# A change to a kernel

A Trainium2 kernel in raw Bass. Each change is traced through the code before it is run; then its result is given, and at the end why.

## The kernel

This version passes the check below. Parts that the changes do not touch are left out, as marked.

~~~python
from contextlib import ExitStack
import numpy as np
import concourse.bass as bass
import concourse.mybir as mybir
F32 = mybir.dt.float32
I32 = mybir.dt.int32
U32 = mybir.dt.uint32
ALU = mybir.AluOpType
ACT = mybir.ActivationFunctionType
AX = mybir.AxisListType
N = 3125
P = 125
NT = N // P
D = 256
DK = D // 128
LANES = 128
GROUP = 8
STEP = 2 * GROUP
RING = 4
QUADS = 2 * RING
E_MAIN = 50000
E_GAT = 32768
CHUNK = 4 * P
FULL = N // CHUNK
CHUNKS = [(c * CHUNK, min(CHUNK, N - c * CHUNK)) for c in range(FULL + 1)]
ROUND = 12582912.0
EPS = 1e-5
BIG = 1e30
def edge_tiles(edges):
    most = (edges + NT * (LANES - 1)) // LANES
# ... lines 31 to 44 stand in the diff
    def __init__(self, eng, sem):
        self.eng, self.sem, self.n, self.turn = eng, sem, 0, 0
    def done(self, ins):
        ins.then_inc(self.sem, 1)
        self.n += 1
    def then(self, ins):
        self.done(ins)
        self.eng.wait_ge(self.sem, self.turn + self.n)
    def enter(self, i, each):
        self.first, self.each, self.turn = self.n, each, i * each
    def leave(self, turns):
        assert self.n == self.first + self.each, (self.n - self.first, self.each)
        self.n, self.turn = self.first + self.each * turns, 0
class PoolDma:
    def __init__(self, nc, ctx):
        self.sems = [ctx.enter_context(nc.semaphore(f"pool_dma{h}")) for h in range(RING)]
        self.base = [0] * RING
    def wait(self, eng, h, dmas):
        eng.wait_ge(self.sems[h], dmas * 16 + self.base[h])
    def finished(self, h, dmas):
        self.base[h] += 16 * dmas
class Phase:
    cleared = []
    def __init__(self, nc, name):
        self.nc, self.name, self.ctx = nc, name, ExitStack()
        self.sems = []
# ... lines 71 to 81 left out
    def sem(self, name):
        self.sems.append(self.nc.alloc_semaphore(f"{self.name}_{name}"))
        return self.sems[-1]
    def psum(self, name, shape):
        return self.ctx.enter_context(self.nc.psum_tensor(f"{self.name}_{name}", shape, F32))
    def block(self):
        return self.ctx.enter_context(self.nc.Block())
class Arena:
    def __init__(self, tensor, at, end=ARENA):
        self.t, self.at, self.end = tensor, at, end
# ... lines 92 to 103 left out
def over(ap, n):
    return ap.unsqueeze(2).to_broadcast([ap.shape[0], ap.shape[1], n])
def across(ap, n):
    return ap.unsqueeze(1).to_broadcast([ap.shape[0], n, ap.shape[1]])
def constants(nc, ctx, arena):
    def sb(name, shape):
        return ctx.enter_context(nc.sbuf_tensor(name, shape, F32))[:, :]
# ... lines 111 to 115 left out
        "after": sb("after", [LANES, LANES]),
        "lane": sb("lane", [LANES, LANES]),
# ... lines 118 to 123 left out
    with Phase(nc, "const") as ph:
        s = ph.sem("set")
        block = ph.block()
        @block.gpsimd
        def _(pool):
# ... lines 129 to 133 left out
            pool.iota(c["tile_i"], pattern=[[1, T_MAIN]], base=0, channel_multiplier=0).then_inc(s, 1)
# ... lines 135 to 143 left out
        @block.vector
        def _(dve):
            dve.wait_ge(s, 5)
# ... lines 147 to 164 stand in the diff
    count = a.take(NT)
# ... lines 166 to 177 stand in the diff
        counted = ph.sem("counted")
# ... lines 179 to 187 stand in the diff
        def _(sp):
            view = lambda v: v.rearrange("(p i) -> p i", p=parts)
            sp.dma_start(key_i, view(key)).then_inc(loaded, 16)
            sp.dma_start(oth_i, view(other)).then_inc(loaded, 16)
            if weight is not None:
                sp.dma_start(wgt, view(weight)).then_inc(loaded, 16)
            sp.wait_ge(padded, 1)
            sp.dma_start(table.rearrange("(p t) c -> p (t c)", p=LANES),
                         pads.rearrange("p t c -> p (t c)")).then_inc(table_clear, 16)
            sp.wait_ge(table_clear, 16)
        @block.vector
        def _(dve):
# ... lines 200 to 204 left out
            dve.wait_ge(loaded, 32 if weight is None else 48)
# ... lines 206 to 230 left out
            each = 2
# ... lines 232 to 239 left out
            dve.tensor_copy(slot_i, slot_f).then_inc(slots_ready, 1)
# ... lines 241 to 246 left out
                st.then(dve.tensor_scalar(out, place_f[0:rows], float(NT - 1), scale, ALU.min, ALU.mult))
        @block.tensor
        def _(pe):
# ... lines 250 to 281 stand in the diff
        block = ph.block()
        @block.sync
        def _(sp):
            for view, table in loads:
                sp.dma_start(view, table.rearrange("(t p) c -> p t c", p=LANES)).then_inc(s, 16)
            sp.wait_ge(s, 16 * len(loads))
def graph_sum(nc, name, c, arena, rows, rec, places, acc, tiles, weighted, degree=None, places_all=None):
    a = Arena(arena, TMP_AT, REC_AT)
    msg = a.take(RING, GROUP, D)
    hot = a.take(RING, GROUP, P)
    idx = a.take(RING, GROUP, dtype=I32)
    mark = a.take(tiles) if degree is not None else None
    bodies = tiles // (RING * GROUP)
    with Phase(nc, name) as ph:
        turns = ph.sem("pool_turns")
        idx_ready = [ph.sem(f"idx_ready{h}") for h in range(RING)]
        gathered = c["pool_dma"]
        hot_ready = [ph.sem(f"hot_ready{h}") for h in range(RING)]
        summed = ph.sem("quads_summed")
        freed = ph.sem("psum_freed")
        step = ph.sem("dve_step")
        ps = ph.psum("sum", [LANES, 2, 4, D])
        ps_deg = ph.psum("deg", [LANES, 512]) if degree is not None else None
        block = ph.block()
        @block.scalar
        def _(act):
            with act.Fori(0, bodies) as i:
                for h in range(RING):
                    act.wait_ge(summed, i * QUADS + (2 * h + 2))
                    act.copy(idx[:, h, :], rec[:, bass.ds((i * RING + h) * GROUP, GROUP), 0].bitcast(I32))\
                       .then_inc(idx_ready[h], 1)
# ... lines 313 to 324 left out
        def _(pe):
            pe.sem_inc(summed, QUADS)
            with pe.Fori(0, bodies) as i:
                for h in range(RING):
                    pe.wait_ge(hot_ready[h], i + 1)
                    gathered.wait(pe, h, i * GROUP + GROUP)
                    for q in range(2):
                        pe.wait_ge(freed, i * QUADS + (2 * h + q + 1))
# ... lines 333 to 340 left out
                        last.then_inc(summed, 1)
        for h in range(RING):
            gathered.finished(h, GROUP * bodies)
        @block.vector
        def _(dve):
# ... lines 346 to 374 stand in the diff
                    st.then(dve.tensor_scalar(mark[0:P], places_all, c["lane"][0:P, bass.ds(b, 1)], None,
                                              ALU.is_equal))
                    st.then(dve.scalar_tensor_tensor(mark[0:P], mark[0:P], 1.0, ps_deg[0:P, 0:tiles], ALU.mult,
                                                     ALU.mult, accum_out=degree[:, bass.ds(b, 1)]))
                st.leave(NT)
OUT_BANKS = 4
def quads():
# ... lines 382 to 388 stand in the diff
        quad_ready = ph.sem("quad_ready")
        transposed = ph.sem("transposed")
        copied = ph.sem("copied")
        stored = ph.sem("stored")
        asked = ph.sem("root_asked")
# ... lines 394 to 399 stand in the diff
                sp.dma_start(to, of).then_inc(loaded, 16)
            if table is not None:
                rows = table.rearrange("(t p) d -> p t d", p=P)
                for q, (t, n) in enumerate(quads()):
                    sp.wait_ge(quad_ready, q + 1)
                    sp.dma_start(rows[:, t:t + n, :], y[:, t:t + n, :]).then_inc(stored, 16)
                sp.wait_ge(stored, 16 * len(quads()))
        @block.vector
        def _(dve):
            st = Steps(dve, step)
            if loads:
                dve.wait_ge(loaded, 16 * len(loads))
            prepare(dve, st, quad_ready, asked, rooted)
# ... lines 413 to 425 left out
        def _(act):
            if roots is not None:
                act.wait_ge(asked, 1)
                act.activation(roots, roots, ACT.Sqrt).then_inc(rooted, 1)
            for q, (t, n) in enumerate(quads()):
                for k in range(DK):
                    u = DK * q + k
                    act.wait_ge(transposed, u + 1)
                    act.copy(yt[:, k, t * P:(t + n) * P], ps[:, u % 8, 0:n * P]).then_inc(copied, 1)
def row_statistics(dve, st, x, stats, mean, root, spare):
    with dve.Fori(0, NT) as t:
        dve.bn_stats(stats[:, bass.ds(t, 1), :].rearrange("p a b -> p (a b)"),
                     x[:, bass.ds(t, 1), :].rearrange("p a b -> p (a b)")).then_inc(st.sem, 1)
# ... lines 439 to 443 left out
    st.then(dve.tensor_tensor(spare, stats[:, :, 1], mean, ALU.subtract))
    st.then(dve.tensor_tensor(spare, spare, spare, ALU.mult))
# ... lines 446 to 452 stand in the diff
    def prepare(dve, st, quad_ready, asked, rooted):
        row_statistics(dve, st, x, stats, mean, root, spare).then_inc(asked, 1)
        dve.wait_ge(rooted, 1)
        st.then(dve.reciprocal(root, root))
        for t, n in quads():
# ... lines 458 to 465 stand in the diff
        multiplied = ph.sem("multiplied")
        written = ph.sem("written")
        free = ph.sem("psum_free")
# ... lines 469 to 474 stand in the diff
                sp.dma_start(w, w_dram.rearrange("(k p) f -> p k f", p=LANES)).then_inc(loaded, 16)
        @block.tensor
        def _(pe):
            pe.wait_ge(loaded, 16 * len(products) + 16)
            def chunk(n, at, cols):
                for fo in range(m):
                    pe.wait_ge(free, n * m + (fo + 1))
                    parts = [(rhs, w, k) for rhs, w, _ in products for k in range(w.shape[1])]
# ... lines 483 to 490 left out
        def _(act):
            with nc.allow_non_contiguous_dma(reason="a column of biases"):
                act.dma_start(bias[0], bias[1].rearrange("(m p) -> p m", p=LANES)).then_inc(loaded, 16)
            act.wait_ge(loaded, 16 * len(products) + 16)
            act.sem_inc(free, m)
            def chunk(n, at, cols):
                for fo in range(m):
                    act.wait_ge(multiplied, n * m + (fo + 1))
                    act.activation(out[:, fo, bass.ds(at, cols)], ps[:, fo, 0:cols], func,
                                   bias=bias[0][:, fo:fo + 1]).then_inc(free, 1)
# ... lines 501 to 504 left out
        def _(dve):
            if stats is None:
                return
            def chunk(n, at, cols):
                for fo in range(m):
                    dve.wait_ge(free, n * m + (m + fo + 1))
                    dve.bn_stats(stats[:, fo, bass.ds(n * 6, 6)], out[:, fo, bass.ds(at, cols)])
# ... lines 512 to 518 stand in the diff
    e = a.take(2, N)
    with Phase(nc, name) as ph:
        loaded = ph.sem("loaded")
        step = ph.sem("dve_step")
        asked = ph.sem("root_asked")
        rooted = ph.sem("root_ready")
        scaled = ph.sem("scale_ready")
        act_step = ph.sem("act_step")
# ... lines 527 to 532 stand in the diff
                sp.dma_start(g, gamma.rearrange("(m p) -> p m", p=LANES)).then_inc(loaded, 16)
                sp.dma_start(b, beta.rearrange("(m p) -> p m", p=LANES)).then_inc(loaded, 16)
        @block.vector
        def _(dve):
# ... lines 537 to 547 left out
            for f in range(m):
                dve.wait_ge(split, f + 1)
                st.then(dve.tensor_scalar(e[:, f % 2, :], e[:, f % 2, :], 1.0, -1.0, ALU.min, ALU.add))
                dve.tensor_tensor(h[:, f, :], h[:, f, :], e[:, f % 2, :], ALU.add).then_inc(freed, 1)
        @block.scalar
        def _(act):
# ... lines 554 to 556 left out
            for f in range(m):
                if f >= 2:
                    act.wait_ge(freed, f - 1)
                act.activation(e[:, f % 2, :], h[:, f, :], ACT.Exp, bias=shift[:, f:f + 1],
                               scale=scale[:, f:f + 1]).then_inc(act_step, 1)
# ... lines 562 to 568 stand in the diff
        added = ph.sem("added")
        step = ph.sem("dve_step")
# ... lines 571 to 576 stand in the diff
        def _(sp):
            sp.dma_start(w, w_dram.rearrange("(k p) f -> p k f", p=LANES)).then_inc(loaded, 16)
            if bias is not None:
                sp.dma_start(bias[0], bias[1].unsqueeze(0).to_broadcast([P, D])).then_inc(loaded, 16)
            for to, of in loads:
                sp.dma_start(to, of).then_inc(loaded, 16)
# ... lines 583 to 589 left out
        def _(pe):
            pe.wait_ge(loaded, 16 * n_loads)
            for t in range(NT):
                if t >= 8:
                    pe.wait_ge(added, t - 7)
                for k in range(ks):
                    last = pe.matmul(ps[0:P, t % 8, 0:D], ht[:, k, t * P:(t + 1) * P], w[:, k, :],
                                     start=(k == 0), stop=(k == ks - 1))
                last.then_inc(multiplied, 1)
        @block.vector
        def _(dve):
# ... lines 601 to 604 left out
            for t in range(NT):
# ... lines 606 to 610 left out
                else:
                    dve.tensor_copy(out[:, t, :], ps[0:P, t % 8, 0:D]).then_inc(added, 1)
def add_scaled(nc, name, x, acc, scale=None, bias=None):
    with Phase(nc, name) as ph:
        loaded = ph.sem("loaded")
        step = ph.sem("dve_step")
        block = ph.block()
        @block.sync
        def _(sp):
            if bias is not None:
                sp.dma_start(bias[0], bias[1].unsqueeze(0).to_broadcast([P, D])).then_inc(loaded, 16)
        @block.vector
        def _(dve):
            st = Steps(dve, step)
            if scale is not None:
                st.then(dve.tensor_tensor(acc, acc, over(scale, D), ALU.mult))
            if bias is not None:
# ... lines 628 to 634 stand in the diff
            for i in range(len(hidden))]
    b_sb = [a.take(2, widths[i] // LANES) for i in range(len(hidden))]
    wl_sb = a.take(2, widths[-1] // LANES * D).rearrange("p h (k f) -> p h k f", f=D)
# ... lines 638 to 643 left out
    turns = count // 2
# ... lines 645 to 650 left out
        for at in range(n_ch + stages - 1):
# ... lines 652 to 654 left out
    with Phase(nc, name) as ph:
        loaded = [ph.sem(f"weights_loaded{h}") for h in range(2)]
# ... lines 657 to 663 left out
        b_m = ph.sem("bias_multiplied")
        step = ph.sem("dve_step")
        ps_h = ph.psum("hidden", [LANES, 4, 512])
# ... lines 667 to 672 stand in the diff
        per_turn = 2 * len(pairs)
        def last_use(u):
            return max(v for v in range(-per_turn, u) if v % per_turn % OUT_BANKS == u % OUT_BANKS) + 1 + per_turn
        @block.sync
        def _(sp):
            sp.dma_start(lb_sb, last_b).then_inc(small_loaded, 16)
# ... lines 679 to 693 left out
        def _(pe):
# ... lines 695 to 711 left out
            with pe.Fori(0, turns) as i:
                for h in range(2):
                    pe.wait_ge(loaded[h], i * (16 * n_w) + 16 * n_w)
                    for s, n in order():
                        at, cols = CHUNKS[n]
# ... lines 717 to 745 left out
        def _(act):
# ... lines 747 to 751 left out
            with act.Fori(0, turns) as i:
                for h in range(2):
                    act.wait_ge(loaded[h], i * (16 * n_w) + 16 * n_w)
                    for s, n in order():
                        if s == stages - 1:
                            continue
                        at, cols = CHUNKS[n]
                        for m in range(units[s]):
                            act.wait_ge(multiplied[s], hid(i, h, n, s) + (m + 1))
                            act.activation(h_sb[s][:, n % 2, m, 0:cols],
                                           ps_h[:, banks[s][m % len(banks[s])], 0:cols], func,
                                           bias=b_sb[s][:, h, m:m + 1]).then_inc(written[s], 1)
# ... lines 764 to 790 left out
    st.then(dve.tensor_scalar(rank, c["lane"][0:P, 0:e], -1.0, float(e), ALU.mult, ALU.add))
# ... lines 792 to 809 left out
    return (a.take(e, rows=P), a.take(NT, e, rows=P), a.take(NT, e, rows=P), a.take(NT, e, rows=P),
            a.take(NT, rows=P), a.take(NT, rows=P), a.take(NT, rows=P), a.take(NT, rows=P))
def router(nc, name, c, a, src_t, w_dram, b_dram, scores, gates=None, softmax=False):
# ... lines 813 to 817 left out
    tmp = best_two_places(a, e) if gates is not None else None
    with Phase(nc, name) as ph:
        loaded = ph.sem("loaded")
# ... lines 821 to 826 left out
        ps = ph.psum("scores", [LANES, 512])
        view = ps[0:P, 0:NT * e].rearrange("p (t e) -> p t e", e=e)
        block = ph.block()
        @block.sync
        def _(sp):
            with nc.allow_non_contiguous_dma(reason="few scores: short rows"):
                sp.dma_start(w, w_dram.rearrange("(k p) e -> p k e", p=LANES)).then_inc(loaded, 16)
            sp.dma_start(b, b_dram.unsqueeze(0).to_broadcast([P, e])).then_inc(loaded, 16)
        @block.tensor
        def _(pe):
            pe.wait_ge(loaded, 32)
            for t in range(NT):
                for k in range(ks):
                    last = pe.matmul(view[:, t, :], src_t[:, k, t * P:(t + 1) * P], w[:, k, :],
                                     start=(k == 0), stop=(k == ks - 1))
            last.then_inc(multiplied, 1)
# ... lines 843 to 858 left out
        def _(act):
            if softmax:
                act.wait_ge(soft, 1)
                act.activation(scores, scores, ACT.Exp).then_inc(soft_done, 1)
            if gates is not None:
                act.wait_ge(asked, 1)
                act.activation(tmp[6], tmp[6], ACT.Exp).then_inc(answered, 1)
def choose_half(nc, name, c, a, scores, gate, row_dram, chosen):
    row = a.take(N, rows=P)
    spare = a.take(N, rows=P)
# ... lines 869 to 873 left out
        block = ph.block()
        @block.sync
        def _(sp):
            with nc.allow_non_contiguous_dma(reason="one word of each partition"):
                sp.dma_start(row_dram.rearrange("(t p) -> p t", p=P), scores).then_inc(moved, 16)
            sp.wait_ge(moved, 16)
            sp.dma_start(row, row_dram.unsqueeze(0).to_broadcast([P, N])).then_inc(moved, 16)
            sp.wait_ge(moved, 32)
# ... lines 882 to 893 left out
                st.then(dve.scalar_tensor_tensor(spare[:, lo:hi], row[:, lo:hi], own, c["after"][0:P, 0:P],
                                                 ALU.is_equal, ALU.mult, accum_out=part[:, 2, t:t + 1]))
# ... lines 896 to 898 left out
HEADS = 4
GE = 4
ROW = HEADS * GE + HEADS
# ... lines 902 to 908 stand in the diff
    sums = a.take(NT, ROW, rows=P)
    att = a.take(2, HEADS * GE, rows=P)
    w_sb = a.take(DK, HEADS * GE)
# ... lines 912 to 918 left out
    weight = b.take(T_GAT, HEADS)
    ring = b.take(RING, GROUP, SRC_ROW)
    idx = b.take(RING, GROUP, dtype=I32)
    hot = b.take(RING, GROUP, P)
    head = lambda v: v.rearrange("p t (h g) -> p t h g", h=HEADS)
    def node_terms():
        with Phase(nc, name + "_terms") as ph:
            loaded, multiplied, step, stored = (ph.sem(x) for x in ("loaded", "multiplied", "dve_step", "stored"))
            ready = ph.sem("node_ready")
            ps = ph.psum("h", [LANES, 512])
# ... lines 929 to 931 left out
            def _(sp):
                sp.dma_start(w_sb, w["W_gat"].rearrange("(k p) e -> p k e", p=LANES)).then_inc(loaded, 16)
                for i, n in enumerate(("att_src", "att_dst")):
                    sp.dma_start(att[:, i, :], w[n].rearrange("h g -> (h g)").unsqueeze(0)
                                 .to_broadcast([P, HEADS * GE])).then_inc(loaded, 16)
                sp.wait_ge(ready, 1)
                sp.dma_start(src_table.rearrange("(t p) d -> p t d", p=P), node).then_inc(stored, 16)
                sp.wait_ge(stored, 16)
            @block.tensor
            def _(pe):
                pe.wait_ge(loaded, 48)
                for t in range(NT):
                    for k in range(DK):
                        last = pe.matmul(view[:, t, :], src_t[:, k, t * P:(t + 1) * P], w_sb[:, k, :],
                                         start=(k == 0), stop=(k == DK - 1))
                last.then_inc(multiplied, 1)
# ... lines 948 to 959 left out
    def gather(ph, table, column, width, keep):
        turns = ph.sem("pool_turns")
# ... lines 962 to 964 left out
        bodies = T_GAT // (RING * GROUP)
        rows = flat(ring.rearrange("p r g w -> p (r g) w"))[:, 0:RING * GROUP * width]\
# ... lines 967 to 1010 left out
            def _(pool):
                pool_side(pool)
            @block.scalar
            def _(act):
                act_side(act)
# ... lines 1016 to 1024 left out
                        st.then(dve.tensor_tensor(miss, over(of[:, :, 1], P), across(c["lane"][:, 0:P], GROUP),
                                                  ALU.is_equal))
# ... lines 1027 to 1061 left out
            def _(sp):
                sp.wait_ge(ready, 1)
                sp.dma_start(dst_table.rearrange("(t p) d -> p t d", p=P), target).then_inc(stored, 16)
                sp.wait_ge(stored, 16)
# ... lines 1066 to 1084 left out
            def _(act):
                act.wait_ge(asked, 1)
                act.activation(self_e, self_e, ACT.Exp).then_inc(answered, 1)
# ... lines 1088 to 1092 left out
            def _(pool):
                pool_side(pool)
            @block.scalar
            def _(act):
                act_side(act)
# ... lines 1098 to 1116 left out
            def _(act):
                act.wait_ge(asked, 1)
                act.activation(weight, weight, ACT.Exp).then_inc(answered, 1)
# ... lines 1120 to 1122 left out
            hot_ready = ph.sem("hot_ready")
# ... lines 1124 to 1135 left out
                        dve.tensor_tensor(hot[:, h, :, :], over(of[:, :, 1], P), across(c["lane"][:, 0:P], GROUP),
                                          ALU.is_equal).then_inc(hot_ready, 1)
# ... lines 1138 to 1163 left out
        root = f.take(NT, rows=P)
        par = f.take(3, k, rows=P)
        tmp = best_two_places(f, GE)
        with Phase(nc, name + "_norm") as ph:
            loaded, step, asked, rooted, e_asked, e_done = (
                ph.sem(x) for x in ("loaded", "dve_step", "root_asked", "root_ready", "exp_asked", "exp_done"))
            block = ph.block()
            @block.sync
            def _(sp):
                for i, n in enumerate(("b_gat", "ln_gamma", "ln_beta")):
                    sp.dma_start(par[:, i, :], w[n].unsqueeze(0).to_broadcast([P, k])).then_inc(loaded, 16)
# ... lines 1175 to 1201 left out
            def _(act):
                act.wait_ge(asked, 1)
                act.activation(root, root, ACT.Sqrt).then_inc(rooted, 1)
                act.wait_ge(e_asked, 1)
                act.activation(tmp[6], tmp[6], ACT.Exp).then_inc(e_done, 1)
# ... lines 1207 to 1213 left out
def last_norm(nc, name, a, x, y, gamma, beta, out):
    stats = a.take(NT, 6, rows=P)
    mean, root, spare = (a.take(NT, rows=P) for _ in range(3))
    g = a.take(D, rows=P)
    b = a.take(D, rows=P)
    with Phase(nc, name) as ph:
        loaded, step, asked, rooted, ready, stored = (
            ph.sem(s) for s in ("loaded", "dve_step", "root_asked", "root_ready", "quad_ready", "stored"))
        block = ph.block()
        @block.sync
        def _(sp):
            sp.dma_start(g, gamma.unsqueeze(0).to_broadcast([P, D])).then_inc(loaded, 16)
            sp.dma_start(b, beta.unsqueeze(0).to_broadcast([P, D])).then_inc(loaded, 16)
            rows = out.rearrange("(t p) d -> p t d", p=P)
            for q, (t, n) in enumerate(quads()):
                sp.wait_ge(ready, q + 1)
                sp.dma_start(rows[:, t:t + n, :], x[:, t:t + n, :]).then_inc(stored, 16)
            sp.wait_ge(stored, 16 * len(quads()))
# ... lines 1232 to 1246 left out
        def _(act):
            act.wait_ge(asked, 1)
            act.activation(root, root, ACT.Sqrt).then_inc(rooted, 1)
def residual_layers(nc, w, out):
    Phase.cleared = []
    dram = lambda name, shape, dt=F32: nc.dram_tensor(name, shape, dt, kind="Internal").ap()
    by_dst = dram("edges_by_dst", (T_MAIN * LANES, 4))
    by_src = dram("edges_by_src", (T_MAIN * LANES, 4))
    by_gat = dram("gat_edges_by_dst", (T_GAT * LANES, 4))
    rows = [dram(f"rows{i}", (N, D)) for i in range(5)]
# ... lines 1257 to 1259 left out
    with ExitStack() as ctx:
        arena = ctx.enter_context(nc.sbuf_tensor("arena", [LANES, ARENA], F32))[:, :]
        sb = lambda name, shape, dt=F32: ctx.enter_context(nc.sbuf_tensor(name, shape, dt))[:, :]
        c = constants(nc, ctx, arena)
        at_dst = sb("places_by_dst", [1, T_MAIN], I32)
        at_src = sb("places_by_src", [1, T_MAIN], I32)
# ... lines 1266 to 1275 stand in the diff
        yt = arena[:, YT_AT:YT_AT + DK * N].rearrange("p (k n) -> p k n", k=DK)
# ... lines 1277 to 1287 stand in the diff
            for t, n in quads():
                dve.scalar_tensor_tensor(y[:, t:t + n, :], y[:, t:t + n, :], eps1, acc[:, t:t + n, :],
                                         ALU.mult, ALU.add).then_inc(quad_ready, 1)
        to_features(nc, "L0g_mix", c, arena, y, yt, mix)
        wide = lambda at, m: arena[:, at:at + m * N].rearrange("p (m n) -> p m n", m=m)
# ... lines 1293 to 1323 stand in the diff
        graph_sum(nc, "L1g_sum", c, arena, rows[1], rec_src, at_src, flat(acc), T_MAIN, True)
        add_scaled(nc, "L1g_add", x, acc, bias=(row_bias, w["L1_gnn_bias"]))
        layer_norm(nc, "L1f_norm", c, arena, x, y, yt)
        a = tmp()
        scores, gate2, gate1 = a.take(NT, 1, rows=P), a.take(NT, 2, rows=P), a.take(NT, 1, rows=P)
        at = a.at
        router(nc, "L1f_router", c, a, yt, w["L1_ffn_wr"], w["L1_ffn_br"], scores)
        a.at = at
        choose_half(nc, "L1f_choose", c, a, flat(scores), flat(gate1), score_row, max(1, int(0.5 * N)) - 1)
        add_gates(nc, "L1f_gates", x, y, gate1, gate2)
        a.at = at
# ... lines 1335 to 1342 left out
        def mean(dve, st, quad_ready, asked, rooted):
            for t, n in quads():
                dve.tensor_tensor(acc[:, t:t + n, :], acc[:, t:t + n, :], over(inv[:, t:t + n], D),
                                  ALU.mult).then_inc(quad_ready, 1)
# ... lines 1347 to 1352 stand in the diff
        project(nc, "L2g_rows", ht, w2l, w["L2_gnn_W2l"], acc, table=rows[3])
        project(nc, "L2g_own", ht, w2r, w["L2_gnn_W2r"], x, (row_bias, w["L2_gnn_b2"]), add=True)
        graph_sum(nc, "L2g_sum2", c, arena, rows[3], rec_dst, at_dst, flat(acc), T_MAIN, False)
# ... lines 1356 to 1372 left out
        gates = a.take(NT, 16, rows=P)
        at = a.at
        scores = a.take(NT, 16, rows=P)
        router(nc, "L3f_router", c, a, yt, w["L3_ffn_gate_w"], w["L3_ffn_gate_b"], scores, gates)
        a.at = at
# ... lines 1378 to 1382 left out
        block = ph.block()
        @block.vector
        def _(dve):
            dve.tensor_tensor(x, x, y, ALU.add)
            dve.tensor_copy(gates[:, :, 0:1], gate)
            dve.tensor_copy(gates[:, :, 1:2], gate)
# ... lines 1389 to 1391 left out
        block = ph.block()
        @block.vector
        def _(dve):
            st = Steps(dve, step)
            st.then(first(dve))
            dve.reciprocal(inv, inv)
def kernel(**inputs):
# ... lines 1399 to 1404 left out
    w1, b1, w2 = arrays["L1_ffn_w1"], arrays["L1_ffn_b1"], arrays["L1_ffn_w2"]
# ... lines 1406 to 1417 left out
~~~

## The check

Each version is built for the chip and then run in the instruction-level simulator with its race detector on. The run must end, and the outputs must be finite and agree with the reference within bounds. A version can fail by a data race, a semaphore race, a deadlock, NaN or inf, wrong values, a read of memory that it has not written, or a refusal by the build. The simulator fills memory that was never written with NaN and refuses most reads of bytes that still belong to an earlier tile.

## Change 1, to the kernel above

~~~diff
--- before.py
+++ after.py
@@ -31,14 +31,16 @@
     return -(-most // (RING * GROUP)) * (RING * GROUP)
 T_MAIN = edge_tiles(E_MAIN)
 T_GAT = edge_tiles(E_GAT)
-X_AT = 0
-Y_AT = X_AT + NT * D
+Y_AT = 0
 ACC_AT = Y_AT + NT * D
-YT_AT = ACC_AT + NT * D
-TMP_AT = YT_AT + DK * N
+LATER_AT = ACC_AT + NT * D
+WEIGHTS_AT = LATER_AT + 2304
+YT_AT = WEIGHTS_AT + 4096
+X_AT = YT_AT + DK * N
+TMP_AT = X_AT + NT * D
+ARENA = X_AT + 8 * N
 REC_MAIN = 4 * T_MAIN
 REC_GAT = 4 * T_GAT
-ARENA = TMP_AT + 8 * N
 REC_AT = ARENA - 2 * REC_MAIN - REC_GAT
 EARLY_AT = REC_AT - (LANES + 2 * T_MAIN)
 class Steps:
@@ -147,18 +149,65 @@
             dve.tensor_copy(c["lane"], c["lane_i"])
             dve.tensor_copy(c["tile"], c["tile_i"])
     return c
-def bucket_sort(nc, name, c, arena, key, other, weight, parts, tiles, place_scale, table, places, places_all):
+class Scatter:
+    def __init__(self, c, a, parts, n_each, table):
+        self.dma, self.table, self.parts, self.n_each = c["pool_dma"], table, parts, n_each
+        self.turns, self.at = n_each // STEP, 0
+        assert self.turns * STEP == n_each
+        self.place(a)
+    def place(self, a):
+        self.rec = a.take(self.n_each, 4, rows=self.parts)
+        self.slot = a.take(self.n_each, rows=self.parts, dtype=I32)
+        self.rec_ring = a.take(2, GROUP, 4, rows=self.parts)
+        self.slot_ring = a.take(2, GROUP, rows=self.parts, dtype=I32)
+    def run(self, ph, pool, turns=None):
+        turns = self.turns - self.at if turns is None else turns
+        copied = ph.sem("ring_copied")
+        counts = ph.sem("ring_turns")
+        def turn(i, at, first=False):
+            for h in range(2):
+                if not first:
+                    self.dma.wait(pool, h, at * GROUP)
+                of = (at * 2 + h) * GROUP
+                pool.tensor_copy(self.rec_ring[:, h, :, :], self.rec[:, bass.ds(of, GROUP), :])
+                pool.tensor_copy(self.slot_ring[:, h, :], self.slot[:, bass.ds(of, GROUP)]).then_inc(copied, 1)
+                pool.wait_ge(copied, i * 2 + (h + 1))
+                pool.sem_inc(counts, 1)
+                for j in range(GROUP):
+                    pool.indirect_dma_start(
+                        self.table,
+                        bass.IndirectOffsetOnAxis(ap=self.slot_ring[:, h, j:j + 1].bitcast(U32), axis=0),
+                        self.rec_ring[:, h, j, :], None).then_inc(self.dma.sems[h], 16)
+        first = 0
+        if self.at == 0:
+            turn(0, 0, first=True)
+            first = 1
+        if turns > first:
+            with pool.Fori(first, turns) as i:
+                turn(i, i + self.at)
+        self.at += turns
+        if self.at == self.turns:
+            for h in range(2):
+                self.dma.wait(pool, h, self.turns * GROUP)
+                self.dma.finished(h, self.turns * GROUP)
+def beside_work(ph, block, job):
+    if job is not None:
+        @block.gpsimd
+        def _(pool):
+            job[0].run(ph, pool, job[1])
+def bucket_sort(nc, name, c, arena, key, other, weight, parts, tiles, place_scale, scatter, places, places_all,
+                spill=None, beside=None):
     n_each = key.shape[0] // parts
-    a = Arena(arena, 0)
+    table, rec, slot_i = scatter.table, scatter.rec, scatter.slot
+    a = Arena(arena, X_AT, EARLY_AT)
     key_i = a.take(n_each, rows=parts, dtype=I32)
     oth_i = a.take(n_each, rows=parts, dtype=I32)
     wgt = a.take(n_each, rows=parts)
     key_f = a.take(n_each, rows=parts)
     bucket = a.take(n_each, rows=parts)
     slot_f = a.take(n_each, rows=parts)
-    slot_i = a.take(n_each, rows=parts, dtype=I32)
-    rec = a.take(n_each, 4, rows=parts)
-    hot = a.take(NT, n_each, rows=parts)
+    shared = a.take(NT * max(n_each, tiles))
+    hot = shared[0:parts, 0:NT * n_each].rearrange("p (b i) -> p b i", b=NT)
     run = a.take(2, n_each, rows=parts)
     pads = a.take(tiles, 4)
     total = a.take(NT, rows=parts)
@@ -166,12 +215,8 @@
     tiles_of = a.take(NT)
     upto = a.take(NT)
     first = a.take(NT)
-    cmp = a.take(tiles, NT)
+    cmp = shared[:, 0:NT * tiles].rearrange("p (t b) -> p t b", b=NT)
     place_f = a.take(tiles)
-    rec_ring = a.take(2, GROUP, 4, rows=parts)
-    slot_ring = a.take(2, GROUP, rows=parts, dtype=I32)
-    bodies = n_each // STEP
-    assert bodies * STEP == n_each and parts * n_each == key.shape[0]
     with Phase(nc, name) as ph:
         loaded = ph.sem("edges_loaded")
         step = ph.sem("dve_step")
@@ -179,9 +224,6 @@
         padded = ph.sem("pads_set")
         table_clear = ph.sem("table_clear")
         slots_ready = ph.sem("slots_ready")
-        turns = ph.sem("pool_turns")
-        ring_ready = [ph.sem(f"ring_ready{h}") for h in range(2)]
-        scattered = c["pool_dma"]
         ps = ph.psum("sums", [LANES, 2, 512])
         block = ph.block()
         @block.sync
@@ -250,32 +292,15 @@
             pe.wait_ge(step, 1 + 8 + NT)
             pe.matmul(ps[:, 0, 0:NT], c["ones"][0:parts, :], total, start=True, stop=True)
             pe.matmul(ps[:, 1, 0:NT], c["before"][0:parts, :], total, start=True, stop=True).then_inc(counted, 1)
+        beside_work(ph, block, beside)
+        if spill is None:
+            return
         @block.scalar
         def _(act):
             act.wait_ge(slots_ready, 1)
-            def copy_group(g, h):
-                act.copy(rec_ring[:, h, :, :], rec[:, bass.ds(g * GROUP, GROUP), :])
-                act.copy(slot_ring[:, h, :], slot_i[:, bass.ds(g * GROUP, GROUP)]).then_inc(ring_ready[h], 1)
-            for h in range(2):
-                copy_group(h, h)
-            with act.Fori(1, bodies) as i:
-                for h in range(2):
-                    scattered.wait(act, h, i * GROUP)
-                    copy_group(i * 2 + h, h)
-        @block.gpsimd
-        def _(pool):
-            pool.wait_ge(table_clear, 16)
-            with pool.Fori(0, bodies) as i:
-                for h in range(2):
-                    pool.wait_ge(ring_ready[h], i + 1)
-                    pool.sem_inc(turns, 1)
-                    for j in range(GROUP):
-                        pool.indirect_dma_start(
-                            table, bass.IndirectOffsetOnAxis(ap=slot_ring[:, h, j:j + 1].bitcast(U32), axis=0),
-                            rec_ring[:, h, j, :], None).then_inc(scattered.sems[h], 16)
-            for h in range(2):
-                scattered.wait(pool, h, GROUP * bodies)
-                scattered.finished(h, GROUP * bodies)
+            for to, of in zip(spill, (flat(rec), slot_i)):
+                act.dma_start(to, of).then_inc(table_clear, 16)
+            act.wait_ge(table_clear, 48)
 def load_records(nc, name, loads):
     with Phase(nc, name) as ph:
         s = ph.sem("loaded")
@@ -346,29 +371,35 @@
             st = Steps(dve, step)
             dve.sem_inc(freed, 2)
             st.then(dve.memset(acc, 0.0))
-            each = RING * GROUP + (RING if weighted else 0)
-            with dve.Fori(0, bodies) as i:
-                st.enter(i, each)
+            def one_hot(i, h):
+                dve.wait_ge(summed, i * QUADS + (2 * h + 2))
+                of = rec[:, bass.ds((i * RING + h) * GROUP, GROUP), :]
+                hit = dve.tensor_tensor(hot[:, h, :, :], over(of[:, :, 1], P), across(c["lane"][:, 0:P], GROUP),
+                                        ALU.is_equal)
+                if weighted:
+                    st.then(hit)
+                    hit = dve.tensor_tensor(hot[:, h, :, :], hot[:, h, :, :], over(of[:, :, 2], P), ALU.mult)
+                hit.then_inc(hot_ready[h], 1)
+            def add_group(i, h):
+                _, place = nc.values_load_multi_w_load_instructions(
+                    places[0:1, bass.ds((i * RING + h) * GROUP, GROUP)], engines=(mybir.EngineType.DVE,),
+                    min_val=0, max_val=(NT - 1) * D)
+                for q in range(2):
+                    dve.wait_ge(summed, i * QUADS + (QUADS + 2 * h + q + 1))
+                    for j in range(4):
+                        to = acc[:, bass.ds(place[4 * q + j], D)]
+                        st.then(dve.tensor_tensor(to, to, ps[0:P, q, j, :], ALU.add))
+                    dve.sem_inc(freed, 1)
+            for h in range(RING):
+                one_hot(0, h)
+            with dve.Fori(0, bodies - 1) as i:
+                st.enter(i, RING * GROUP + (RING if weighted else 0))
                 for h in range(RING):
-                    dve.wait_ge(summed, i * QUADS + (2 * h + 2))
-                    of = rec[:, bass.ds((i * RING + h) * GROUP, GROUP), :]
-                    hit = dve.tensor_tensor(hot[:, h, :, :], over(of[:, :, 1], P), across(c["lane"][:, 0:P], GROUP),
-                                            ALU.is_equal)
-                    if weighted:
-                        st.then(hit)
-                        hit = dve.tensor_tensor(hot[:, h, :, :], hot[:, h, :, :], over(of[:, :, 2], P), ALU.mult)
-                    hit.then_inc(hot_ready[h], 1)
-                for h in range(RING):
-                    _, place = nc.values_load_multi_w_load_instructions(
-                        places[0:1, bass.ds((i * RING + h) * GROUP, GROUP)], engines=(mybir.EngineType.DVE,),
-                        min_val=0, max_val=(NT - 1) * D)
-                    for q in range(2):
-                        dve.wait_ge(summed, i * QUADS + (QUADS + 2 * h + q + 1))
-                        for j in range(4):
-                            to = acc[:, bass.ds(place[4 * q + j], D)]
-                            st.then(dve.tensor_tensor(to, to, ps[0:P, q, j, :], ALU.add))
-                        dve.sem_inc(freed, 1)
-            st.leave(bodies)
+                    add_group(i, h)
+                    one_hot(i + 1, h)
+            st.leave(bodies - 1)
+            for h in range(RING):
+                add_group(bodies - 1, h)
             if degree is not None:
                 with dve.Fori(0, NT) as b:
                     st.enter(b, 2)
@@ -382,7 +413,7 @@
     return [(t, min(4, NT - t)) for t in range(0, NT, 4)]
 def flat(ap):
     return ap.rearrange("p a b -> p (a b)")
-def to_features(nc, name, c, arena, y, yt, prepare, table=None, loads=(), roots=None):
+def to_features(nc, name, c, arena, y, yt, prepare, table=None, loads=(), roots=None, beside=None):
     with Phase(nc, name) as ph:
         loaded = ph.sem("loaded")
         step = ph.sem("dve_step")
@@ -394,6 +425,7 @@
         rooted = ph.sem("root_ready")
         ps = ph.psum("t", [LANES, 8, 512])
         block = ph.block()
+        beside_work(ph, block, beside)
         @block.sync
         def _(sp):
             for to, of in loads:
@@ -446,7 +478,7 @@
     st.then(dve.tensor_tensor(root, stats[:, :, 2], stats[:, :, 5], ALU.add))
     st.then(dve.scalar_tensor_tensor(root, root, 1.0 / (2 * half), spare, ALU.mult, ALU.add))
     return dve.tensor_scalar_add(root, root, EPS)
-def layer_norm(nc, name, c, arena, x, y, yt, table=None, loads=()):
+def layer_norm(nc, name, c, arena, x, y, yt, table=None, loads=(), beside=None):
     a = Arena(arena, TMP_AT)
     stats = a.take(NT, 6, rows=P)
     mean, root, spare = (a.take(NT, rows=P) for _ in range(3))
@@ -458,8 +490,8 @@
             part = y[:, t:t + n, :]
             st.then(dve.tensor_tensor(part, x[:, t:t + n, :], over(mean[:, t:t + n], D), ALU.subtract))
             dve.tensor_tensor(part, part, over(root[:, t:t + n], D), ALU.mult).then_inc(quad_ready, 1)
-    to_features(nc, name, c, arena, y, yt, prepare, table, loads, roots=root)
-def dense(nc, name, products, bias, out, func, stats=None):
+    to_features(nc, name, c, arena, y, yt, prepare, table, loads, roots=root, beside=beside)
+def dense(nc, name, products, bias, out, func, stats=None, beside=None):
     m = out.shape[1]
     with Phase(nc, name) as ph:
         loaded = ph.sem("weights_loaded")
@@ -469,6 +501,7 @@
         counted = ph.sem("stats_done")
         ps = ph.psum("out", [LANES, m, 512])
         block = ph.block()
+        beside_work(ph, block, beside)
         @block.sync
         def _(sp):
             for _, w, w_dram in products:
@@ -512,7 +545,7 @@
             with dve.Fori(0, FULL) as n:
                 chunk(n, n * CHUNK, CHUNK)
             chunk(FULL, FULL * CHUNK, N - FULL * CHUNK)
-def batch_norm_elu(nc, name, a, h, stats, gamma, beta):
+def batch_norm_elu(nc, name, a, h, stats, gamma, beta, beside=None):
     m = h.shape[1]
     mv = a.take(m, 2)
     g, b, scale, shift = (a.take(m) for _ in range(4))
@@ -527,6 +560,7 @@
         split = ph.sem("split_ready")
         freed = ph.sem("exp_freed")
         block = ph.block()
+        beside_work(ph, block, beside)
         @block.sync
         def _(sp):
             with nc.allow_non_contiguous_dma(reason="a column of parameters"):
@@ -562,7 +596,7 @@
                 act.wait_ge(act_step, f + 1)
                 act.activation(h[:, f, :], h[:, f, :], ACT.Relu, bias=shift[:, f:f + 1],
                                scale=scale[:, f:f + 1]).then_inc(split, 1)
-def project(nc, name, ht, w, w_dram, out, bias=None, add=False, loads=(), table=None):
+def project(nc, name, ht, w, w_dram, out, bias=None, add=False, loads=(), table=None, beside=None):
     with Phase(nc, name) as ph:
         loaded = ph.sem("loaded")
         multiplied = ph.sem("multiplied")
@@ -571,6 +605,7 @@
         stored = ph.sem("stored")
         ps = ph.psum("out", [LANES, 8, 512])
         block = ph.block()
+        beside_work(ph, block, beside)
         ks = w.shape[1]
         n_loads = 1 + (bias is not None) + len(loads)
         @block.sync
@@ -628,7 +663,7 @@
                 dve.wait_ge(loaded, 16)
                 st.then(dve.tensor_tensor(acc, acc, across(bias[0], NT), ALU.add))
             st.then(dve.tensor_tensor(x, x, acc, ALU.add))
-def experts(nc, name, c, a, yt, target, hidden, last_w, gates, bias_gates, last_b, count, func):
+def experts(nc, name, c, a, yt, target, hidden, last_w, gates, bias_gates, last_b, count, func, beside=None):
     widths = [w.shape[2] for w, _ in hidden]
     ins = [D] + widths
     w_sb = [a.take(2, ins[i] // LANES * widths[i]).rearrange("p h (k f) -> p h k f", f=widths[i])
@@ -667,6 +702,7 @@
         ps_o = ph.psum("out", [LANES, OUT_BANKS, 2, D])
         banks = [list(range(4))] if stages == 2 else [[0, 1], [2, 3]]
         block = ph.block()
+        beside_work(ph, block, beside)
         def hid(i, h, n, s):
             return i * (2 * n_ch * units[s]) + (h * n_ch + n) * units[s]
         pairs = [(t, min(2, NT - t)) for t in range(0, NT, 2)]
@@ -902,7 +938,7 @@
 SRC_ROW = 24
 DST_ROW = 8
 def attention_scores(nc, name, c, arena, src_t, rec, places, w, scores_out, gates, src_table, dst_table):
-    a = Arena(arena, Y_AT, YT_AT)
+    a = Arena(arena, Y_AT, LATER_AT)
     node = a.take(NT, SRC_ROW, rows=P)
     best = a.take(NT, ROW, rows=P)
     target = a.take(NT, DST_ROW, rows=P)
@@ -1266,10 +1302,18 @@
         at_gat = sb("places_gat", [1, T_GAT], I32)
         bucket_of = c["bucket_of"]
         degree = sb("degree", [P, NT])
-        bucket_sort(nc, "sort_dst", c, arena, w["dst"], w["src"], None, P, T_MAIN, D, by_dst, at_dst, bucket_of)
-        bucket_sort(nc, "sort_src", c, arena, w["src"], w["dst"], w["edge_weight"], P, T_MAIN, D, by_src, at_src, None)
+        n_main, n_gat = E_MAIN // P, E_GAT // LANES
+        a = Arena(arena, ACC_AT)
+        scatter_dst = Scatter(c, a, P, n_main, by_dst)
+        scatter_gat = Scatter(c, a, LANES, n_gat, by_gat)
+        scatter_src = Scatter(c, Arena(arena, LATER_AT, WEIGHTS_AT), P, n_main, by_src)
+        gat_spill = dram("gat_records", (LANES, 4 * n_gat)), dram("gat_slots", (LANES, n_gat), I32)
+        bucket_sort(nc, "sort_dst", c, arena, w["dst"], w["src"], None, P, T_MAIN, D, scatter_dst, at_dst, bucket_of)
+        bucket_sort(nc, "sort_src", c, arena, w["src"], w["dst"], w["edge_weight"], P, T_MAIN, D, scatter_src, at_src,
+                    None, beside=(scatter_dst, 4))
         e = w["L2_ffn_edge_index"]
-        bucket_sort(nc, "sort_gat", c, arena, e[1, :], e[0, :], None, LANES, T_GAT, ROW, by_gat, at_gat, None)
+        bucket_sort(nc, "sort_gat", c, arena, e[1, :], e[0, :], None, LANES, T_GAT, ROW, scatter_gat, at_gat, None,
+                    spill=gat_spill, beside=(scatter_dst, 4))
         def node(at, rows=P):
             return arena[0:rows, at:at + NT * D].rearrange("p (t d) -> p t d", d=D)
         x, y, acc = node(X_AT), node(Y_AT), node(ACC_AT)
@@ -1277,11 +1321,14 @@
         rec = Arena(arena, REC_AT)
         rec_dst, rec_src, rec_gat = rec.take(T_MAIN, 4), rec.take(T_MAIN, 4), rec.take(T_GAT, 4)
         tmp = lambda: Arena(arena, TMP_AT, REC_AT)
-        load_records(nc, "load_dst", [(rec_dst, by_dst)])
         x_view = w["x"].rearrange("(t p) d -> p t d", p=P)
         eps1 = sb("one_plus_eps", [P, 1])
         layer_norm(nc, "L0g_norm", c, arena, x, y, yt, rows[0],
-                   loads=[(x, x_view), (eps1, w["L0_gnn_eps"].unsqueeze(0).to_broadcast([P, 1]))])
+                   loads=[(x, x_view), (eps1, w["L0_gnn_eps"].unsqueeze(0).to_broadcast([P, 1]))],
+                   beside=(scatter_dst, 3))
+        with Phase(nc, "sort_dst_end") as ph:
+            beside_work(ph, ph.block(), (scatter_dst, None))
+        load_records(nc, "load_dst", [(rec_dst, by_dst)])
         graph_sum(nc, "L0g_sum", c, arena, rows[0], rec_dst, at_dst, flat(acc), T_MAIN, False, degree, bucket_of)
         def mix(dve, st, quad_ready, asked, rooted):
             st.then(dve.tensor_scalar_add(eps1, eps1, 1.0))
@@ -1293,31 +1340,41 @@
         weight = lambda at, k, f: arena[:, at:at + k * f].rearrange("p (k f) -> p k f", k=k)
         small = sb("column_bias", [LANES, 8])
         stats = sb("batch_stats", [LANES, 8 * 6 * len(CHUNKS)]).rearrange("p (m s) -> p m s", m=8)
-        h1, h2, h3 = wide(X_AT, 4), wide(TMP_AT, 8), wide(ACC_AT, 4)
-        w1, w2, w3, w4 = weight(ACC_AT, 2, 512), weight(ACC_AT, 4, 1024), weight(X_AT, 8, 512), weight(Y_AT, 4, 256)
-        spaces = {1: TMP_AT, 2: X_AT, 3: TMP_AT}
+        h1, h2, h3 = wide(Y_AT, 4), wide(X_AT, 8), wide(Y_AT, 4)
+        w1, w2, w3, w4 = (weight(WEIGHTS_AT, k, f) for k, f in ((2, 512), (4, 1024), (8, 512), (4, 256)))
+        turns = {1: (2, 1), 2: (8, 3), 3: (8, 1)}
         for i, (src, h, ws) in enumerate(((yt, h1, w1), (h1, h2, w2), (h2, h3, w3)), 1):
             m = h.shape[1]
             dense(nc, f"L0g_mlp{i}", [(src, ws, w[f"L0_gnn_W{i}"])], (small[:, 0:m], w[f"L0_gnn_b{i}"]), h,
-                  ACT.Identity, stats[:, 0:m, :])
-            batch_norm_elu(nc, f"L0g_bn{i}", Arena(arena, spaces[i]), h, stats[:, 0:m, :],
-                           w[f"L0_gnn_g{i}"], w[f"L0_gnn_beta{i}"])
+                  ACT.Identity, stats[:, 0:m, :], beside=(scatter_src, turns[i][0]))
+            batch_norm_elu(nc, f"L0g_bn{i}", Arena(arena, X_AT if i != 2 else Y_AT), h, stats[:, 0:m, :],
+                           w[f"L0_gnn_g{i}"], w[f"L0_gnn_beta{i}"], beside=(scatter_src, turns[i][1]))
         row_bias = sb("row_bias", [P, D])
-        project(nc, "L0g_out", h3, w4, w["L0_gnn_W4"], x, (row_bias, w["L0_gnn_b4"]), add=True, loads=[(x, x_view)])
-        load_records(nc, "load_all", [(rec_dst, by_dst), (rec_src, by_src), (rec_gat, by_gat)])
+        project(nc, "L0g_out", h3, w4, w["L0_gnn_W4"], x, (row_bias, w["L0_gnn_b4"]), add=True, loads=[(x, x_view)],
+                beside=(scatter_src, None))
+        load_records(nc, "load_more", [(rec_dst, by_dst), (rec_src, by_src)])
+        scatter_gat.place(Arena(arena, LATER_AT, WEIGHTS_AT))
+        with Phase(nc, "load_gat_records") as ph:
+            back = ph.sem("loaded")
+            block = ph.block()
+            @block.sync
+            def _(sp):
+                for of, to in zip(gat_spill, (flat(scatter_gat.rec), scatter_gat.slot)):
+                    sp.dma_start(to, of).then_inc(back, 16)
+                sp.wait_ge(back, 32)
         layer_norm(nc, "L0f_norm", c, arena, x, y, yt)
         a = tmp()
         rh = a.take(1, N)
         wr = a.take(2, LANES)
         dense(nc, "L0f_hidden", [(yt, wr, w["L0_ffn_router_w1"])], (small[:, 0:1], w["L0_ffn_router_b1"]), rh, ACT.Relu)
-        a2 = tmp()
-        a2.at = a.at
-        scores, gates = a2.take(NT, 6, rows=P), a2.take(NT, 6, rows=P)
-        router(nc, "L0f_router", c, a2, rh, w["L0_ffn_router_w2"], w["L0_ffn_router_b2"], scores, gates, softmax=True)
-        a2.at = a.at + 2 * NT * 6
-        experts(nc, "L0f", c, a2, yt, x, [(w["L0_ffn_expert_w1"], w["L0_ffn_expert_b1"]),
+        spare = Arena(arena, WEIGHTS_AT, YT_AT)
+        scores, gates = spare.take(NT, 6, rows=P), spare.take(NT, 6, rows=P)
+        router(nc, "L0f_router", c, spare, rh, w["L0_ffn_router_w2"], w["L0_ffn_router_b2"], scores, gates, softmax=True)
+        experts(nc, "L0f", c, tmp(), yt, x, [(w["L0_ffn_expert_w1"], w["L0_ffn_expert_b1"]),
                                           (w["L0_ffn_expert_w2"], w["L0_ffn_expert_b2"])],
-                w["L0_ffn_expert_w3"], gates, gates, w["L0_ffn_expert_b3"], 6, ACT.Relu)
+                w["L0_ffn_expert_w3"], gates, gates, w["L0_ffn_expert_b3"], 6, ACT.Relu,
+                beside=(scatter_gat, None))
+        load_records(nc, "load_gat", [(rec_gat, by_gat)])
         layer_norm(nc, "L1g_norm", c, arena, x, y, yt)
         wk = tmp().take(2, D)
         project(nc, "L1g_rows", yt, wk, w["L1_gnn_kernel"], acc, table=rows[1])
@@ -1347,6 +1404,7 @@
         to_features(nc, "L2g_mean", c, arena, acc, agg_t, mean)
         a = tmp()
         ht = a.take(4, N)
+        a = Arena(arena, LATER_AT, YT_AT)
         w1l, w1r, w2l, w2r = a.take(2, 512), a.take(2, 512), a.take(4, D), a.take(4, D)
         dense(nc, "L2g_hidden", [(agg_t, w1l, w["L2_gnn_W1l"]), (yt, w1r, w["L2_gnn_W1r"])],
               (small[:, 0:4], w["L2_gnn_b1"]), ht, ACT.Relu)
~~~

### Trace

1. The diff, in order.
- Layout: Y 0, ACC 6400, LATER 12800, WEIGHTS 15104, YT 19200, X 25450, TMP 31850, ARENA 50450 words.
- `Scatter` and `beside_work`: Pool now copies records into rings and scatters them, in pieces, beside other phases; semaphores `ring_copied`, `ring_turns`, `pool_dma0/1`.
- `bucket_sort`: scratch at X_AT, `hot` and `cmp` in one `shared` buffer, the old ACT and Pool blocks removed, a spill on ACT counted on `table_clear`.
- `graph_sum`: DVE order rotated.
- `to_features`, `layer_norm`, `dense`, `batch_norm_elu`, `project`, `experts`: `beside`.
- `attention_scores`: arena end.
- `residual_layers`: new homes for weights, activations, records and router scratch, and later loads.

2. Layout. T_MAIN is 416 and T_GAT 288, so REC_AT = 50450 - 3328 - 1152 = 45970 and EARLY_AT = 45010. ARENA was 25450 + 25000 = 50450 before too, so the total does not grow. Sort scratch has 45010 - 25450 = 19560 words. It needs six arrays of 400, `shared` 25*416 = 10400, `run` 800, `pads` 1664, `place_f` 416 and a few of 25, about 15800. It fits, and EARLY_AT keeps its constants.

3. Does a scatter's staging survive until used? One main scatter takes 1600 + 400 + 64 + 16 = 2080 words, the GAT one 1024 + 256 + 64 + 16 = 1360. dst is 6400..8480, gat 8480..9840, src 12800..14880, below 15104. `L0g_norm` writes Y, YT, X and TMP, none of them ACC; `acc` is cleared only in `L0g_sum`, after "sort_dst_end". For src, h1 and h3 end at 12500, h2 starts at 25450, and weights lie in 15104..19200 (8*512 = 4096 exactly). Batch-norm scratch lies at X or Y, where the neighbouring activation is dead. gat is placed again at 12800 after src finishes in "L0g_out". All three survive.

4. Ring turns. scatter_dst has 400/16 = 25 turns: 4, 4, 3, then 14. In the first run `turn(0, 0, first=True)` brings `copied` to 1 and 2; `Fori(1, 4)` waits 3..8. In the next, at=4, a fresh `copied` waits 1..8, and `self.dma.wait(pool, h, at * GROUP)` asks for 4*8*16 = 512 at its first trip, the exact total of that half so far. The last trip, 24, asks for 3072, then the closing wait 3200, and `finished` adds 3200 to the base. scatter_src: 2+1+8+3+8+1 = 23, then 2. No other `pool_dma` user sits between the pieces of one scatter: `L0g_sum` runs after dst ends and before src starts. Balanced.

5. Does `copied` cover both copies, when only the slot copy increments it? The Trainium skill's page on the GPSIMD engine says each core starts instruction N+1 as it finishes its share of N, and the increment needs all eight cores. So the slot copy's completion follows the record copy on every core. The ring's reuse is held by the DMA wait before the copies. Closed.

6. The removed Pool block carried `pool.wait_ge(table_clear, 16)`. Is table clearing still before scattering? SP retains `sp.wait_ge(table_clear, 16)`, and the scatter is in a later phase, so for dst and src the order stands.

7. `sort_gat` has the spill. SP: `sp.dma_start(table..., pads...).then_inc(table_clear, 16)`, then `sp.wait_ge(table_clear, 16)`. ACT: `act.wait_ge(slots_ready, 1)`, then two DMAs each `.then_inc(table_clear, 16)`, then `act.wait_ge(table_clear, 48)`. Can SP's 16 be reached by increments other than its own? SP's DMA starts after `padded`, ACT's after `slots_ready`, both raised by DVE. The printed lines have nothing make `slots_ready` wait for the clearing DMA: the users of `table_clear` shown are SP and ACT only. The clearing DMA and the spills are therefore unordered. With the clear at 0 of 16 and the first spill at 16, the wait of 16 passes; mixed partial counts pass too. The Trainium skill's DMA page warns that two DMAs in flight on one semaphore can fill a wait before the first has landed. ACT's wait of 48 is a sound total, so the phase still ends with all three landed and data is unlikely to suffer, but SP's wait of 16 is one that different increments can meet. This is a finding.

8. `graph_sum`: bodies = 13. `one_hot(0, h)` waits 2h+2, met by PE's initial 8. `add_group(i, h)` waits up to 8i+2h+10, and `one_hot(i + 1, h)` waits 8(i+1)+2h+2, the same number, so hot half h has been read. Can it lock? PE's body 1, half 0 needs hot_ready 2, given after `add_group(0, 0)`; DVE then wants quads 2 and 3, whose hots came from the prologue, and `freed` goes 2, 3, 4. At i=11 the one-hot reads rec up to 416; the epilogue adds body 12. Steps per trip: 32, plus 4 if weighted, as `enter` says. `leave(12)` agrees. No lock.

9. `shared`: `hot` on `parts` rows, later `cmp` on 128, both DVE work; the statements that use them are left out, so nothing more is claimed.

10. Later spaces. TMP now has 45970 - 31850 = 14120 words. `graph_sum` takes 8192 + 4000 + 32 + 416 = 12640. L2's `ht` takes 12500, and its 4096 weight words go to LATER..YT (6400). Router scratch for 6 experts fits 4096 words at WEIGHTS. `experts` depends on widths that are not printed, so its total cannot be formed. rec_gat is loaded after the experts phase, whose Pool job ends with the closing wait. `gat_spill` is read back only after ACT's 48.

11. Forecast. The scatter pieces, placement and rotated sum hold on the printed lines. The fault that stands is `sp.wait_ge(table_clear, 16)` in "sort_gat", which unordered spill increments can satisfy; the race detector covers just this. It is structural rather than dependent on values, and comes early. An unseen DVE wait, or a detector lenient towards a harmless wait, would leave a pass; the experts' space is a smaller risk.

Verdict before the run: it fails with a semaphore race (chance of passing: 30 in 100).

### Result

The version failed with a semaphore race.

~~~text
SemaphoreRace: Activation (I-760) increments semaphore 123:sort_gat_table_clear from 16 to 32 and is not ordered after SP (I-763)'s wait for it >= 16, which can be met by SP (I-534) (incremented it to 16) and also by this update: on hardware the wait may pass after either.
~~~

## Trying a fix

Step 7 found this. Activation I-760, taking semaphore 123 from 16 to 32, is a spill DMA's increment; SP I-763 is the wait for 16, and SP I-534 is the clearing DMA. The spills need their own semaphore, with a total of 32.

~~~diff
--- before.py
+++ after.py
@@ -296,10 +296,11 @@
         if spill is None:
             return
+        spilled = ph.sem("spilled")
         @block.scalar
         def _(act):
             act.wait_ge(slots_ready, 1)
             for to, of in zip(spill, (flat(rec), slot_i)):
-                act.dma_start(to, of).then_inc(table_clear, 16)
-            act.wait_ge(table_clear, 48)
+                act.dma_start(to, of).then_inc(spilled, 16)
+            act.wait_ge(spilled, 32)
 def load_records(nc, name, loads):
     with Phase(nc, name) as ph:
~~~

Only SP's clearing DMA now raises `table_clear`, and ACT waits for both spills on `spilled` at their sum, 32. SP still holds the phase for the clear, so all three transfers end inside it. One more semaphore is a small cost. The larger risk is a second fault in later phases that the first one hid, above all the expert scratch, the scatter pieces or the moved buffers, whose lines are partly left out. Chance of passing: 72 in 100.

The patched version passed the check.

The run confirms that the build, the race detector and the values accept the patched version; it was not run on a chip. The patch cures the fault. `spilled` counts the two spills and `table_clear` the clearing DMA, so no order is added and the spills may still overlap the clear. Nothing of the change is given up. The later phases named as risks in the forecast drew no message. The printed lines show no other place to mend.

## Why change 1 failed

For a wait for at least a count, an increment that it did not count is safe if ordered after the wait, or after the increments that the wait counted. The spills had neither order. The race detector's message names the missing order after the wait, and says that this update can also meet the wait. Before the change `table_clear` had one producer, the clearing DMA, and its waits on SP and Pool could be met by nothing else.

A chip would likely not be harmed (not run). Nothing printed follows SP's wait on SP. In the failing version ACT's wait for 48 = 16 + 2 * 16 needs all three DMAs, and the GAT scatter runs in a later phase, if the block's end joins ACT, whose code is not printed.

The trace in hindsight. Step 7 decided it, and it holds: it names the wait, the three DMAs that raise the semaphore and the missing order. Recounted, these hold too: REC_AT 50450 - 3328 - 1152 = 45970, the closing scatter wait 25 * 8 * 16 = 3200, 12 loop trips for 13 bodies, 8192 + 4000 + 32 + 416 = 12640.

Step 7 rested on left-out DVE lines for what precedes `slots_ready`; the message settles that no order came from there. The doubt in step 11 about a lenient detector is settled too. Step 9's left-out users of `shared` and step 10's unformed experts sum were left as they were, and the patched version passed with both.

To carry over. When a change adds increments of an existing semaphore, check each wait for at least a count that does not count them: if the new increments are ordered neither after that wait nor after the increments it counted, and can stand in for one of those, it can be met by the wrong one, even where a final wait for the full total is sound.
